# A change to a kernel

A Trainium2 kernel in raw Bass. Each change is traced through the code before it is run; then its result is given, and at the end why.

## The inputs

The reference program's inputs, by name, type and shape:

~~~text
L0_attn_x: float32 [8, 256, 128]
L0_attn_Wq: float32 [16, 64, 128]
L0_attn_Wk: float32 [16, 64, 128]
L0_attn_Wv: float32 [16, 64, 128]
L0_attn_Wo: float32 [128, 1024]
L0_attn_bo: float32 [128]
L0_ffn_Wqkv: float32 [6, 128, 3072]
L0_ffn_q_scale: float32 [6, 64]
L0_ffn_k_scale: float32 [6, 64]
L0_ffn_Wo: float32 [6, 1024, 128]
L0_ffn_ln_g: float32 [6, 128]
L0_ffn_ln_b: float32 [6, 128]
L0_ffn_W1: float32 [6, 128, 682]
L0_ffn_b1: float32 [6, 682]
L0_ffn_W2: float32 [6, 341, 128]
L0_ffn_b2: float32 [6, 128]
L0_c: float32 [8, 128]
L0_wmod: float32 [128, 768]
L1_attn_Wq: float32 [128, 1024]
L1_attn_Wk: float32 [128, 1024]
L1_attn_Wv: float32 [128, 1024]
L1_attn_Wo: float32 [1024, 128]
L1_ffn_w_gate: float32 [352, 128]
L1_ffn_w_up: float32 [352, 128]
L1_ffn_w_down: float32 [128, 352]
L1_c: float32 [8, 128]
L1_wmod: float32 [128, 768]
~~~

## The kernel

This version passes the check below. Parts that the changes do not touch are left out, as marked.

~~~python
from contextlib import ExitStack
import numpy as np
import concourse.bass as bass
from concourse import mybir
ALU = mybir.AluOpType
ACT = mybir.ActivationFunctionType
AX = mybir.AxisListType
F32 = mybir.dt.float32
BF16 = mybir.dt.bfloat16
P = 128
B, S = 8, 256
T = B * S
DH = 64
PAIRS = 8
INNER = PAIRS * P
DEPTH = 6
WIN = 32
FI = 341
FCH = [(0, 128), (128, 128), (256, FI - 256)]
QI = 352
QCH = [(0, 128), (128, 128), (256, QI - 256)]
CH = 512
NCH = T // CH
SC0 = float(np.float32(1.0) / np.float32(0.04))
LN_EPS = 1e-5
NSCALE, NFLOOR, NBIAS = float(2.0 ** 24), float(2.0 ** -62), float(12 * np.log(2.0))
MASKED = -1.0e30
FIRST = 8
C_G, C_B, C_B2, C_B1A, C_B1G, C_QS, C_QSR, C_KS, C_KSR, NV = 0, 1, 2, 3, 6, 9, 10, 11, 12, 13
class Chain:
    def __init__(self, e, sem, base):
        self.e, self.sem, self.base, self.n = e, sem, base, 0
    def __call__(self, instruction):
        self.n += 1
        instruction.then_inc(self.sem, 1)
        self.e.wait_ge(self.sem, self.base + self.n)
def build(nc, xT, cT, wmod, bo, w0, w1, wl, f1, f2, cols, tabs, mask, mats, wgu, wd, out):
    ctx = ExitStack()
    with ctx:
        def sb(name, shape, dt=F32):
            return ctx.enter_context(nc.sbuf_tensor(name, shape, dt))
        def sem(name):
            return ctx.enter_context(nc.semaphore(name))
        X = sb("X", [P, T])
        R = sb("R", [P, T])
        H = sb("H", [P, T])
        WB = sb("WB", [P, 4 * INNER])
        WA = sb("WA", [P, 6 * INNER])
        W1 = sb("W1", [P, 2 * FI])
        W2 = sb("W2", [P, 3, P])
        CO = sb("CO", [P, DEPTH * NV])
        TAB = sb("TAB", [P, 4, S])
        LT = sb("LT", [P, 4, S])
        MSK = sb("MSK", [P, 256])
        MSKB = sb("MSKB", [P, 256], BF16)
        MAT = sb("MAT", [P, 3, P])
        IDB = sb("IDB", [P, P], BF16)
        CT = sb("CT", [P, 2, B])
        CE = sb("CE", [P, 2, B])
        CR = sb("CR", [P, 2, B])
        WM = sb("WM", [P, 2, 6 * P])
        MOD = sb("MOD", [P, 2, 6, B])
        MT = sb("MT", [P, 2, 2, 2, B])
        BO = sb("BO", [P, 2])
        KC = sb("KC", [P, 4])
        xs = sb("xs", [P, S])
        sq = sb("sq", [P, 2, 512])
        t1 = sb("t1", [P, 2, 512])
        t2 = sb("t2", [P, 2, 512])
        rl = sb("rl", [P, 2, 260])
        rn = sb("rn", [P, 2, 260])
        k1 = sb("k1", [P, 2, S])
        qz = sb("qz", [P, 2, 2, S])
        kT = sb("kT", [P, 2, WIN + S])
        vb = sb("vb", [P, PAIRS, 2, P])
        mx = sb("mx", [P, 2, 16])
        sm = sb("sm", [P, 2, 16])
        rq = sb("rq", [P, 2, 4])
        nb = sb("nb", [P, 2, 4])
        rs = sb("rs", [P, 2, 16])
        al = sb("al", [P, 2, 16])
        dl = sb("dl", [P, 2, 16])
        ls = sb("ls", [P, 2, 16])
        wt = sb("wt", [P, 2, 16])
        s1 = sb("s1", [P, 2, 1024])
        pe_ = sb("pe_", [P, 2, 1024])
        pn = sb("pn", [P, 2, 1024])
        pt = sb("pt", [P, 2, 2, 2, S])
        ot = sb("ot", [P, 2, S])
        yr = sb("yr", [P, S])
        xc = sb("xc", [P, T])
        xq = sb("xq", [P, T])
        hg = sb("hg", [P, 2, 3, CH])
        ga = sb("ga", [P, 3, CH])
        WG = sb("WG", [P, 2, 3, P])
        WD = sb("WD", [P, QI])
        WGT = sb("WGT", [P, 2, QI])
        WDT = sb("WDT", [P, 3, P])
        NQ = 2 * QI
        fa, fsn, fx, fc, ft, fh, fg = (WA[:, i * NQ:(i + 1) * NQ] for i in range(7))
        fs = sb("fs", [P, NQ // 16])
        fr = sb("fr", [P, NQ // 16])
        hT = sb("hT", [P, S])
        h3 = sb("h3", [P, 3, S])
        PS = ctx.enter_context(nc.psum_tensor("PS", [P, 8, 512], F32))
        s_in = sem("s_in")
        s_wb = sem("s_wb")
        s_wa = sem("s_wa")
        s_wf = sem("s_wf")
        s_wq = sem("s_wq")
        s_out = sem("s_out")
        s_pass = sem("s_pass")
        s_bar = sem("s_bar")
        s_v = sem("s_v")
        s_cs = sem("s_cs")
        s_cw = sem("s_cw")
        s_cr = sem("s_cr")
        s_c = sem("s_c")
        s_m = sem("s_m")
        s_xs = sem("s_xs")
        s_qk = sem("s_qk")
        s_rot = sem("s_rot")
        s_vp = sem("s_vp")
        s_sq = sem("s_sq")
        s_ssq = sem("s_ssq")
        s_t1 = sem("s_t1")
        s_t2 = sem("s_t2")
        s_ln = sem("s_ln")
        s_rn = sem("s_rn")
        s_add = sem("s_add")
        s_pl = sem("s_pl")
        s_pz = sem("s_pz")
        s_kn = sem("s_kn")
        s_vev = sem("s_vev")
        s_sc = sem("s_sc")
        s_mx = sem("s_mx")
        s_nb = sem("s_nb")
        s_exp = sem("s_exp")
        s_rs = sem("s_rs")
        s_pn = sem("s_pn")
        s_pt = sem("s_pt")
        s_av = sem("s_av")
        s_oev = sem("s_oev")
        s_wo = sem("s_wo")
        s_y = sem("s_y")
        s_res = sem("s_res")
        g_xs = sem("g_xs")
        g_qk = sem("g_qk")
        g_vp = sem("g_vp")
        g_qev = sem("g_qev")
        g_vev = sem("g_vev")
        g_sc = sem("g_sc")
        g_d = sem("g_d")
        g_mx = sem("g_mx")
        g_exp = sem("g_exp")
        g_w = sem("g_w")
        g_pn = sem("g_pn")
        g_tp = sem("g_tp")
        g_pta = sem("g_pta")
        g_ptv = sem("g_ptv")
        g_av = sem("g_av")
        g_oev = sem("g_oev")
        g_wo = sem("g_wo")
        g_y = sem("g_y")
        g_res = sem("g_res")
        n_x = sem("n_x")
        n_mu = sem("n_mu")
        n_xc = sem("n_xc")
        n_sq = sem("n_sq")
        n_var = sem("n_var")
        n_ln = sem("n_ln")
        n_rs = sem("n_rs")
        n_xn = sem("n_xn")
        f_hg = sem("f_hg")
        f_ge = sem("f_ge")
        f_gu = sem("f_gu")
        f_y = sem("f_y")
        f_res = sem("f_res")
        q_pe = sem("q_pe")
        q_act = sem("q_act")
        q_dve = sem("q_dve")
        COUNTERS = [f_ge, f_gu, f_hg, f_res, f_y, g_av, g_d, g_exp, g_mx,
                    g_oev, g_pn, g_pta, g_ptv, g_qev, g_qk, g_res, g_sc, g_tp,
                    g_vev, g_vp, g_w, g_wo, g_xs, n_ln, n_mu, n_rs, n_sq,
                    n_var, n_x, n_xc, n_xn, q_act, q_dve, q_pe, s_add, s_av,
                    s_exp, s_kn, s_ln, s_mx, s_nb, s_oev, s_pl, s_pn, s_pt,
                    s_qk, s_res, s_rn, s_rot, s_rs, s_sc, s_sq, s_ssq, s_t1,
                    s_t2, s_vev, s_vp, s_wo, s_xs]
        ONES, MEAN, IDN = MAT[:, 0, :], MAT[:, 1, :], MAT[:, 2, :]
        def wait_apart(e, sem, value):
            e.wait_ge(sem, value)
            e.sem_inc(s_pass, 1)
        def barrier(e, k):
            e.drain().then_inc(s_bar, 1)
            wait_apart(e, s_bar, (k + 1) * 5)
        LAYER0 = 4
        AFTER = LAYER0 + 3 * DEPTH
        def ln_dve(e, call, src, dst, shift, affine):
# ... lines 199 to 212 left out
            for c in range(NCH):
                a = c * CH
                e.wait_ge(n_rs, FIRST + c0 + (c + 1))
                e.tensor_tensor(xc[:, a:a + CH], xc[:, a:a + CH], xq[:, a:a + CH],
                                ALU.mult).then_inc(n_xn, 1)
                e.wait_ge(n_xn, FIRST + c0 + (c + 1))
                for hb in range(2):
                    g, o = affine(2 * c + hb)
                    e.tensor_scalar(dst[:, a + hb * S:a + hb * S + S], xc[:, a + hb * S:a + hb * S + S],
                                    g, o, ALU.mult, ALU.add)
        def ln_pe(e, call, src, shift, shifts):
            c0 = call * NCH
            for c in range(NCH):
                a = c * CH
                if shift:
                    e.wait_ge(n_x, FIRST + shifts * NCH + (c + 1))
                e.matmul(PS[:, c, :], MEAN, (xq if shift else src)[:, a:a + CH],
                         start=True, stop=True).then_inc(n_mu, 1)
            for c in range(NCH):
                e.wait_ge(n_sq, FIRST + c0 + (c + 1))
                e.matmul(PS[:, 4 + c, :], MEAN, xq[:, c * CH:(c + 1) * CH],
                         start=True, stop=True).then_inc(n_var, 1)
        def ln_act(e, call):
            c0 = call * NCH
            for c in range(NCH):
                a = c * CH
                e.wait_ge(n_xc, FIRST + c0 + (c + 1))
                e.activation(xq[:, a:a + CH], xc[:, a:a + CH], ACT.Square).then_inc(n_sq, 1)
            for c in range(NCH):
                a = c * CH
                e.wait_ge(n_var, FIRST + c0 + (c + 1))
                e.activation(xq[:, a:a + CH], PS[:, 4 + c, :], ACT.Ln, bias=KC[:, 2:3]).then_inc(n_ln, 1)
                e.wait_ge(n_ln, FIRST + c0 + (c + 1))
                e.activation(xq[:, a:a + CH], xq[:, a:a + CH], ACT.Exp, scale=-0.5).then_inc(n_rs, 1)
        NS = PAIRS
        def steps(e, base, stages):
            last = max(lag for _, lag in stages)
            for s in range(NS):
                for stage, lag in stages:
                    if s >= lag:
                        stage(s - lag, base + (s - lag), 0)
            with e.Fori(1, B) as b:
                for s in range(NS):
                    for stage, lag in stages:
                        stage((s - lag) % NS, base + b * NS + (s - lag), b - 1 if s < lag else b)
            for s in range(NS, NS + last):
                for stage, lag in stages:
                    if s - lag < NS:
                        stage(s - lag, base + ((B - 1) * NS + s - lag), B - 1)
        HPV = 5 * INNER
        def local_pe(e, l):
            wait_apart(e, s_wa, (l + 1) * 16)
            def project(t, n, b):
                p = t % 2
                if t == 0:
                    e.wait_ge(s_xs, FIRST + (l * B + b + 1) * 2)
                e.wait_ge(s_t1, FIRST + n - 1)
                w = t * 512
                e.matmul(PS[:, p, 0:S], WA[:, w:w + P], xs[:, :], start=True, stop=True)
                e.matmul(PS[:, p, S:2 * S], WA[:, w + P:w + 2 * P], xs[:, :],
                         start=True, stop=True).then_inc(s_qk, 1)
            def project_more(t, n, b):
                w = t * 512
                e.wait_ge(s_t2, FIRST + n)
                e.matmul(PS[:, 2, 0:S], WA[:, w + 2 * P:w + 3 * P], xs[:, :], start=True, stop=True)
                e.matmul(PS[:, 2, S:2 * S], WA[:, w + 3 * P:w + 4 * P], xs[:, :],
                         start=True, stop=True).then_inc(s_rot, 1)
                e.wait_ge(s_vev, FIRST + n)
                for j in range(2):
                    i = e.matmul(PS[:, 5, j * P:(j + 1) * P], xs[:, j * P:(j + 1) * P],
                                 WA[:, 4 * INNER + t * P:4 * INNER + (t + 1) * P],
                                 start=True, stop=True)
                i.then_inc(s_vp, 1)
            def norms(t, n, b):
                p = t % 2
                e.wait_ge(s_sq, FIRST + n + 1)
                e.wait_ge(s_ln, FIRST + n)
                e.matmul(PS[:, 3, 0:S], ONES, sq[:, p, S:2 * S], start=True, stop=True)
                for j in range(2):
                    i = e.matmul(PS[:, 3, S + 2 * j:S + 2 * j + 2], sq[:, p, j * P:(j + 1) * P],
                                 MAT[:, 0, 0:P:DH], start=True, stop=True)
                i.then_inc(s_ssq, 1)
            def scores(t, n, b):
                p = t % 2
                e.wait_ge(s_exp, FIRST + n)
                e.wait_ge(s_add, FIRST + n + 1)
                e.wait_ge(s_kn, FIRST + n + 1)
                e.matmul(PS[:, 4, 0:256], IDB[:, :], MSKB[:, :], start=True, stop=False,
                         skip_group_check=True)
                for j in range(2):
                    for h in range(2):
                        for u in range(4):
                            w = j * P + u * WIN
                            o = (2 * j + h) * 64
                            i = e.matmul(PS[u * WIN:(u + 1) * WIN, 4, o:o + 64],
                                         qz[:, p, h, w:w + WIN], kT[:, p, w:w + 64],
                                         start=False, stop=(j == h == 1), skip_group_check=True)
                i.then_inc(s_sc, 1)
            def values(t, n, b):
                p = t % 2
                e.wait_ge(s_pt, FIRST + n + 1)
                e.wait_ge(s_oev, FIRST + n)
                for h in range(2):
                    o = PS[h * DH:(h + 1) * DH, 6, :]
                    e.matmul(o[:, 0:S], vb[:, t, 0, h * DH:(h + 1) * DH], pt[:, p, 0, h, :],
                             start=True, stop=False, skip_group_check=True)
                    i = e.matmul(o[:, P:S], vb[:, t, 1, h * DH:(h + 1) * DH],
                                 pt[:, p, 1, h, 0:P], start=False, stop=True, skip_group_check=True)
                i.then_inc(s_av, 1)
            def project_out(t, n, b):
                p = t % 2
                e.wait_ge(s_oev, FIRST + n + 1)
                if t == 0:
                    e.wait_ge(s_res, FIRST + l * B + b)
                i = e.matmul(PS[:, 7, 0:S], WA[:, HPV + t * P:HPV + (t + 1) * P], ot[:, p, :],
                             start=(t == 0), stop=(t == NS - 1))
                i.then_inc(s_wo, 1)
            steps(e, l * (B * NS), [(scores, 2), (project, 0), (project_out, 4), (project_more, 0),
                                    (norms, 0), (values, 3)])
        def local_act(e, l):
            def squares(t, n, b):
                p = t % 2
                e.wait_ge(s_qk, FIRST + n + 1)
                e.wait_ge(s_ssq, FIRST + n - 1)
                e.activation(sq[:, p, :], PS[:, p, :], ACT.Square).then_inc(s_sq, 1)
                e.wait_ge(s_vp, FIRST + n + 1)
                e.wait_ge(s_av, FIRST + n - 7)
                e.activation(vb[:, t, :, :], PS[:, 5, 0:2 * P].rearrange("p (j d) -> p j d", j=2),
                             ACT.Copy).then_inc(s_vev, 1)
            def norms(t, n, b):
                p = t % 2
                e.wait_ge(s_ssq, FIRST + n + 1)
                e.wait_ge(s_rn, FIRST + n)
                e.activation(rl[:, p, :], PS[:, 3, 0:260], ACT.Ln, bias=KC[:, 0:1],
                             scale=NSCALE).then_inc(s_ln, 1)
                e.wait_ge(s_ln, FIRST + n + 1)
                e.wait_ge(s_kn, FIRST + n - 1)
                e.wait_ge(s_nb, FIRST + n - 1)
                e.activation(rn[:, p, :], rl[:, p, :], ACT.Exp, bias=KC[:, 1:2],
                             scale=-0.5).then_inc(s_rn, 1)
            def exps(t, n, b):
                p = t % 2
                e.wait_ge(s_nb, FIRST + n + 1)
                e.wait_ge(s_pn, FIRST + n - 1)
                e.wait_ge(s_rs, FIRST + n - 1)
                for g in range(4):
                    i = e.activation(pe_[:, p, g * 64:(g + 1) * 64], PS[:, 4, g * 64:(g + 1) * 64],
                                     ACT.Exp, bias=nb[:, p, g:g + 1], scale=rq[:, p, g:g + 1],
                                     accum_out=sm[:, p, g:g + 1])
                i.then_inc(s_exp, 1)
            def evac(t, n, b):
                p = t % 2
                e.wait_ge(s_av, FIRST + n + 1)
                e.wait_ge(s_wo, FIRST + n - 1)
                e.activation(ot[:, p, :], PS[:, 6, 0:S], ACT.Copy).then_inc(s_oev, 1)
            steps(e, l * (B * NS), [(evac, 4), (norms, 1), (exps, 2), (squares, 0)])
        def local_dve(e, l, lv, lt_base):
            for i, col in enumerate((C_QS, C_KS, C_QSR, C_KSR)):
                k = e.tensor_scalar(LT[:, i, :], TAB[:, i, :], CO[:, bass.ds(lv + col, 1)], None, ALU.mult)
            k.then_inc(s_v, 1)
            wait_apart(e, s_v, lt_base + l + 1)
            def tokens(t, n, b):
                if t == 0:
                    e.wait_ge(s_vp, FIRST + n)
                    e.tensor_copy(xs[0:DH, :], R[0:DH, bass.ds(b * S, S)]).then_inc(s_xs, 1)
                    e.tensor_copy(xs[DH:P, 1:S], R[DH:P, bass.ds(b * S, S - 1)]).then_inc(s_xs, 1)
            def rotary(t, n, b):
                p = t % 2
                e.wait_ge(s_sq, FIRST + n + 1)
                e.wait_ge(s_add, FIRST + n - 1)
                e.tensor_tensor(t1[:, p, :], PS[:, p, :], LT[:, 0:2, :].rearrange("p a n -> p (a n)"),
                                ALU.mult).then_inc(s_t1, 1)
                e.wait_ge(s_rot, FIRST + n + 1)
                e.tensor_tensor(t2[:, p, :], PS[:, 2, :], LT[:, 2:4, :].rearrange("p a n -> p (a n)"),
                                ALU.mult).then_inc(s_t2, 1)
            def keys(t, n, b):
                p = t % 2
                e.wait_ge(s_rn, FIRST + n + 1)
                e.wait_ge(s_add, FIRST + n + 1)
                e.wait_ge(s_sc, FIRST + n - 1)
                e.scalar_tensor_tensor(out=kT[:, p, WIN:], in0=rn[:, p, 0:S], scalar=1e12,
                                       in1=k1[:, p, :], op0=ALU.min, op1=ALU.mult).then_inc(s_kn, 1)
            def maxima(t, n, b):
                p = t % 2
                e.wait_ge(s_exp, FIRST + n - 1)
                e.tensor_scalar(rq[:, p, :], rn[:, p, S:S + 4], 1e12, None, ALU.min)
                e.wait_ge(s_sc, FIRST + n + 1)
                e.tensor_reduce(mx[:, p, 0:4], PS[:, 4, 0:256].rearrange("p (g k) -> p g k", g=4),
                                AX.X, ALU.max).then_inc(s_mx, 1)
                e.wait_ge(s_mx, FIRST + n + 1)
                e.scalar_tensor_tensor(out=nb[:, p, :], in0=mx[:, p, 0:4], scalar=-1.0,
                                       in1=rq[:, p, :], op0=ALU.mult, op1=ALU.mult).then_inc(s_nb, 1)
            def sums(t, n, b):
                p = t % 2
                e.wait_ge(s_exp, FIRST + n + 1)
                e.wait_ge(s_pn, FIRST + n - 1)
                e.reciprocal(rs[:, p, 0:4], sm[:, p, 0:4]).then_inc(s_rs, 1)
            def turn(t, n, b):
                p = t % 2
                e.wait_ge(s_pn, FIRST + n + 1)
                e.wait_ge(s_av, FIRST + n - 1)
                v = pn[:, p, 0:256].rearrange("p (j h f k) -> p j h f k", j=2, h=2, f=2)
                for u in range(4):
                    a = u * WIN
                    e.transpose(pt[a:a + WIN, p, :, :, a:a + WIN], v[a:a + WIN, :, :, 1, :])
                    if u:
                        e.transpose(pt[a - WIN:a, p, :, :, a:a + WIN], v[a:a + WIN, :, :, 0, :])
                e.transpose(pt[P - WIN:P, p, 0, :, P:P + WIN],
                            v[0:WIN, 1, :, 0, :]).then_inc(s_pt, 1)
            def residual(t, n, b):
                if t == NS - 1:
                    e.wait_ge(s_wo, FIRST + n + 1)
                    e.tensor_tensor(R[:, bass.ds(b * S, S)], PS[:, 7, 0:S], R[:, bass.ds(b * S, S)],
                                    ALU.add).then_inc(s_res, 1)
            steps(e, l * (B * NS), [(tokens, 0), (maxima, 2), (keys, 1), (rotary, 0), (turn, 3),
                                    (sums, 2), (residual, 4)])
        def local_pool(e, l):
            def add(t, n, b):
                p = t % 2
                e.wait_ge(s_t1, FIRST + n + 1)
                e.wait_ge(s_t2, FIRST + n + 1)
                e.wait_ge(s_kn, FIRST + n - 1)
                e.wait_ge(s_sc, FIRST + n - 1)
                e.tensor_tensor(k1[:, p, :], t1[:, p, S:], t2[:, p, S:], ALU.add).then_inc(s_pl, 1)
                for h in range(2):
                    r = slice(h * DH, (h + 1) * DH)
                    i = e.tensor_tensor(qz[r, p, h, :], t1[r, p, 0:S], t2[r, p, 0:S], ALU.add)
                    if h == 0:
                        i.then_inc(s_pl, 1)
                        e.wait_ge(s_pl, FIRST + 2 * n + 2)
                i.then_inc(s_add, 1)
                e.wait_ge(s_add, FIRST + n + 1)
            def divide(t, n, b):
                p = t % 2
                e.wait_ge(s_rs, FIRST + n + 1)
                e.wait_ge(s_pt, FIRST + n - 1)
                e.tensor_tensor(pn[:, p, 0:256].rearrange("p (g k) -> p g k", g=4),
                                pe_[:, p, 0:256].rearrange("p (g k) -> p g k", g=4),
                                rs[:, p, 0:4].rearrange("p (g o) -> p g o", o=1)
                                .broadcast_to([P, 4, 64]), ALU.mult).then_inc(s_pn, 1)
            steps(e, l * (B * NS), [(add, 0), (divide, 2)])
        def block_pe(e, k):
            e.wait_ge(s_wb, (k + 1) * 16)
            def project(t, n, b):
                if t == 0:
                    e.wait_ge(g_xs, FIRST + k * B + b + 1)
                e.wait_ge(g_qev, FIRST + n)
                e.matmul(PS[:, 0, 0:S], WB[:, t * P:(t + 1) * P], xs[:, :], start=True, stop=True)
                e.matmul(PS[:, 0, S:2 * S], WB[:, INNER + t * P:INNER + (t + 1) * P], xs[:, :],
                         start=True, stop=True).then_inc(g_qk, 1)
                e.wait_ge(g_vev, FIRST + n)
                for j in range(2):
                    i = e.matmul(PS[:, 1, j * P:(j + 1) * P], xs[:, j * P:(j + 1) * P],
                                 WB[:, 2 * INNER + t * P:2 * INNER + (t + 1) * P],
                                 start=True, stop=True)
                i.then_inc(g_vp, 1)
            def scores(t, n, b):
                p = t % 2
                e.wait_ge(g_qev, FIRST + n + 1)
                e.wait_ge(g_d, FIRST + n)
                for j in range(2):
                    for h in range(2):
                        i = e.matmul(PS[:, 2 + j, h * S:(h + 1) * S], qz[:, p, h, j * P:(j + 1) * P],
                                     kT[:, p, WIN:], start=True, stop=True)
                i.then_inc(g_sc, 1)
            def turn(t, n, b):
                p = t % 2
                e.wait_ge(g_pn, FIRST + n + 1)
                e.wait_ge(g_pta, FIRST + n)
                e.wait_ge(g_ptv, FIRST + n)
                for h in range(2):
                    for kt in range(2):
                        for j in range(2):
                            o = kt * S + j * P
                            c = (2 * j + h) * S + kt * P
                            i = e.transpose(PS[:, 4 + h, o:o + P], pn[:, p, c:c + P], IDN)
                i.then_inc(g_tp, 1)
            def values(t, n, b):
                p = t % 2
                e.wait_ge(g_pta, FIRST + n + 1)
                e.wait_ge(g_ptv, FIRST + n + 1)
                e.wait_ge(g_oev, FIRST + n)
                for h in range(2):
                    for kt in range(2):
                        i = e.matmul(PS[h * DH:(h + 1) * DH, 6, 0:S],
                                     vb[:, t, kt, h * DH:(h + 1) * DH], pt[:, p, h, kt, :],
                                     start=(kt == 0), stop=(kt == 1), skip_group_check=True)
                i.then_inc(g_av, 1)
            def project_out(t, n, b):
                p = t % 2
                e.wait_ge(g_oev, FIRST + n + 1)
                if t == 0:
                    e.wait_ge(g_res, FIRST + k * B + b)
                i = e.matmul(PS[:, 7, 0:S], WB[:, 3 * INNER + t * P:3 * INNER + (t + 1) * P],
                             ot[:, p, :], start=(t == 0), stop=(t == NS - 1))
                i.then_inc(g_wo, 1)
            steps(e, k * (B * NS), [(values, 5), (project_out, 6), (project, 0), (turn, 4), (scores, 1)])
        def block_act(e, k):
            def evac_qkv(t, n, b):
                p = t % 2
                e.wait_ge(g_qk, FIRST + n + 1)
                e.wait_ge(g_sc, FIRST + n - 1)
                for h in range(2):
                    r = slice(h * DH, (h + 1) * DH)
                    e.activation(qz[r, p, h, :], PS[r, 0, 0:S], ACT.Copy)
                e.activation(kT[:, p, WIN:], PS[:, 0, S:2 * S], ACT.Copy).then_inc(g_qev, 1)
                e.wait_ge(g_vp, FIRST + n + 1)
                e.wait_ge(g_av, FIRST + n - 7)
                e.activation(vb[:, t, :, :], PS[:, 1, 0:2 * P].rearrange("p (j d) -> p j d", j=2),
                             ACT.Copy).then_inc(g_vev, 1)
            def exps(t, n, b):
                p = t % 2
                e.wait_ge(g_d if k else g_mx, FIRST + n + 1)
                e.wait_ge(g_pn, FIRST + n - 1)
                e.wait_ge(g_w, FIRST + n - 1)
                if k == 0:
                    for g in range(4):
                        i = e.activation(pe_[:, p, g * S:(g + 1) * S], s1[:, p, g * S:(g + 1) * S],
                                         ACT.Exp, bias=nb[:, p, g:g + 1], scale=SC0,
                                         accum_out=sm[:, p, g:g + 1])
                    i.then_inc(g_exp, 1)
                else:
                    e.activation(al[:, p, 4:16], dl[:, p, 4:16], ACT.Exp, scale=DH ** -0.5)
                    e.activation(pe_[:, p, :], s1[:, p, :], ACT.Exp,
                                 scale=DH ** -0.5).then_inc(g_exp, 1)
            def evac_pt(t, n, b):
                p = t % 2
                e.wait_ge(g_tp, FIRST + n + 1)
                e.wait_ge(g_av, FIRST + n - 1)
                e.activation(pt[:, p, 0, :, :].rearrange("p a n -> p (a n)"), PS[:, 4, :],
                             ACT.Copy).then_inc(g_pta, 1)
                if k:
                    e.activation(pt[:, p, 1, :, :].rearrange("p a n -> p (a n)"), PS[:, 5, :],
                                 ACT.Copy).then_inc(g_ptv, 1)
            def evac_o(t, n, b):
                p = t % 2
                e.wait_ge(g_av, FIRST + n + 1)
                e.wait_ge(g_wo, FIRST + n - 1)
                e.activation(ot[:, p, :], PS[:, 6, 0:S], ACT.Copy).then_inc(g_oev, 1)
            def tokens(t, n, b):
                if t == 0:
                    e.wait_ge(g_vp, FIRST + n)
                    e.activation(xs[:, :], H[:, bass.ds(b * S, S)], ACT.Copy).then_inc(g_xs, 1)
            steps(e, k * (B * NS), [(tokens, 0), (evac_o, 5), (evac_qkv, 0), (exps, 2), (evac_pt, 4)])
        def block_dve(e, k):
            SOFT, WGHT = (2, 4), (0, 13)
            before = k * B * NS
            def soft(t, n, b):
                p = t % 2
                chain = Chain(e, s_cs, before * SOFT[0] + (n - before) * SOFT[k])
                e.wait_ge(g_sc, FIRST + n + 1)
                e.wait_ge(g_exp, FIRST + n - 1)
                if k == 0:
                    sv = PS[:, 2:4, :]
                    s1v = s1[:, p, :].rearrange("p (a n) -> p a n", a=2)
                    chain(e.tensor_scalar(s1v, sv, 0.0, -1.0e9, ALU.is_equal, ALU.mult))
                    e.tensor_tensor(s1v, sv, s1v, ALU.add).then_inc(g_d, 1)
                    e.wait_ge(g_d, FIRST + n + 1)
                    chain(e.tensor_reduce(mx[:, p, 0:4], s1[:, p, :].rearrange("p (g q) -> p g q", g=4),
                                          AX.X, ALU.max))
                    e.tensor_scalar(nb[:, p, :], mx[:, p, 0:4], -SC0, None, ALU.mult).then_inc(g_mx, 1)
                else:
                    for j in range(2):
# ... lines 576 to 592 left out
            def weights(t, n, b):
# ... lines 594 to 600 left out
                chain(e.tensor_reduce(ls[:, p, :].rearrange("p (k g) -> p g k", k=4),
                                      pe_[:, p, :].rearrange("p (g k q) -> p g k q", g=4, k=4),
                                      AX.X, ALU.add))
                for i in range(1, 4):
                    c, c1 = slice(4 * i, 4 * i + 4), slice(4 * i - 4, 4 * i)
                    chain(e.tensor_tensor(sm[:, p, c], al[:, p, c], ls[:, p, c1], ALU.mult))
                    chain(e.tensor_tensor(ls[:, p, c], ls[:, p, c], sm[:, p, c], ALU.add))
                chain(e.reciprocal(wt[:, p, :], ls[:, p, :]))
                for i in (2, 1, 0):
# ... lines 610 to 617 left out
            def evac_pt(t, n, b):
                p = t % 2
                e.wait_ge(g_tp, FIRST + n + 1)
                e.wait_ge(g_av, FIRST + n - 1)
                e.tensor_copy(pt[:, p, 1, :, :].rearrange("p a n -> p (a n)"),
                              PS[:, 5, :]).then_inc(g_ptv, 1)
            def residual(t, n, b):
                if t == NS - 1:
                    e.wait_ge(g_wo, FIRST + n + 1)
                    Chain(e, s_cr, k * B + b)(
                        e.tensor_scalar(yr[:, :], PS[:, 7, 0:S], BO[:, k:k + 1],
                                        MOD[:, k, 2, bass.ds(b, 1)], ALU.add, ALU.mult))
                    e.tensor_tensor(X[:, bass.ds(b * S, S)], X[:, bass.ds(b * S, S)], yr[:, :],
                                    ALU.add).then_inc(g_res, 1)
            steps(e, k * (B * NS), [(weights, 3), (soft, 1)] + [(evac_pt, 4)] * (k == 0) + [(residual, 6)])
        def block_pool(e, k):
            def divide(t, n, b):
                p = t % 2
                e.wait_ge(g_w, FIRST + n + 1)
                e.wait_ge(g_tp, FIRST + n - 1)
                if k == 0:
                    v = [a[:, p, :].rearrange("p (g q) -> p g q", g=4) for a in (pn, pe_)]
                    f = rs[:, p, 0:4].rearrange("p (g o) -> p g o", o=1).broadcast_to([P, 4, S])
                else:
                    v = [a[:, p, :].rearrange("p (g k q) -> p g k q", g=4, k=4) for a in (pn, pe_)]
                    f = wt[:, p, :].rearrange("p (k g o) -> p g k o", k=4, o=1).broadcast_to([P, 4, 4, 64])
                e.tensor_tensor(v[0], v[1], f, ALU.mult).then_inc(g_pn, 1)
            steps(e, k * (B * NS), [(divide, 3)])
        def ffn_pe(e, l):
            e.wait_ge(s_wf, (l + 1) * 48)
            def hidden(c):
                for i, (o, w) in enumerate(FCH):
                    if c:
                        e.wait_ge(f_gu, FIRST + l * 12 + (c - 1) * 3 + i + 1)
                    x = H[:, c * CH:(c + 1) * CH]
                    e.matmul(PS[0:w, 2 * i, :], W1[:, o:o + w], x, start=True, stop=True)
                    e.matmul(PS[0:w, 2 * i + 1, :], W1[:, FI + o:FI + o + w], x,
                             start=True, stop=True).then_inc(f_hg, 1)
            def down(c):
                e.wait_ge(f_gu, FIRST + l * 12 + 3 * (c + 1))
                if c >= 2:
                    e.wait_ge(f_res, FIRST + l * 4 + c - 1)
                for i, (o, w) in enumerate(FCH):
                    j = e.matmul(PS[:, 6 + c % 2, :], W2[0:w, i, :], hg[0:w, c % 2, i, :],
                                 start=(i == 0), stop=(i == 2))
                j.then_inc(f_y, 1)
# ... lines 664 to 668 left out
        def ffn_act(e, l, lv):
            for c in range(NCH):
                for i, (o, w) in enumerate(FCH):
                    if c:
                        e.wait_ge(f_gu, FIRST + l * 12 + (c - 1) * 3 + i + 1)
                    wait_apart(e, f_hg, FIRST + l * 12 + 3 * c + i + 1)
                    e.activation(ga[0:w, i, :], PS[0:w, 2 * i + 1, :], ACT.Gelu,
                                 bias=CO[0:w, bass.ds(lv + C_B1G + i, 1)]).then_inc(f_ge, 1)
        def ffn_dve(e, l, lv):
            def residual(c):
                e.wait_ge(f_y, FIRST + l * 4 + c + 1)
                r = R[:, c * CH:(c + 1) * CH]
                e.scalar_tensor_tensor(out=r, in0=PS[:, 6 + c % 2, :], scalar=CO[:, bass.ds(lv + C_B2, 1)],
                                       in1=r, op0=ALU.add, op1=ALU.add).then_inc(f_res, 1)
            for c in range(NCH):
                for i, (o, w) in enumerate(FCH):
# ... lines 685 to 687 left out
                    e.scalar_tensor_tensor(out=hg[0:w, c % 2, i, :], in0=PS[0:w, 2 * i, :],
                                           scalar=CO[0:w, bass.ds(lv + C_B1A + i, 1)], in1=ga[0:w, i, :],
                                           op0=ALU.add, op1=ALU.mult).then_inc(f_gu, 1)
                if c:
                    residual(c - 1)
            residual(NCH - 1)
        def quantize(e, chain, r, x, out, n):
            a, c, t = fa[0:r, 0:n], fc[0:r, 0:n], ft[0:r, 0:n]
            sc, rc = fs[0:r, 0:n // 16], fr[0:r, 0:n // 16]
            def blocks(v):
                return v.rearrange("p (b q) -> p b q", q=16)
            def spread(v):
                return v.rearrange("p (b o) -> p b o", o=1).broadcast_to([r, n // 16, 16])
# ... lines 701 to 705 left out
            chain(e.tensor_tensor(blocks(a), blocks(a), spread(rc), ALU.mult))
            e.tensor_scalar(c, a, 0.25, None, ALU.is_gt)
            chain(e.tensor_scalar(t, a, 5.0, 2.0, ALU.is_gt, ALU.mult))
            for m, v in ((0.75, c), (2.5, t), (1.25, c), (3.5, t), (1.75, c)):
                chain(e.scalar_tensor_tensor(out=v, in0=a, scalar=m, in1=v, op0=ALU.is_gt, op1=ALU.add))
            chain(e.scalar_tensor_tensor(out=c, in0=c, scalar=0.5, in1=t, op0=ALU.mult, op1=ALU.add))
            chain(e.scalar_tensor_tensor(out=c, in0=fsn[0:r, 0:n], scalar=-1.0, in1=c,
                                         op0=ALU.add, op1=ALU.mult))
            return e.tensor_tensor(blocks(out), blocks(c), spread(sc), ALU.mult)
        QC = 13
        W_TILES = [(k, i, w) for k in range(2) for i, (o, w) in enumerate(QCH)]
        def fp4w_dve(e):
            chain = Chain(e, s_v, W_CHAIN0)
            for k, i, w in W_TILES:
                quantize(e, chain, w, WG[0:w, k, i, :], WG[0:w, k, i, :], P).then_inc(q_dve, 1)
                e.wait_ge(q_dve, FIRST + 3 * k + i + 1)
            quantize(e, chain, P, WD[:, :], WD[:, :], QI).then_inc(q_dve, 1)
            e.wait_ge(q_dve, FIRST + 7)
            assert chain.n == 7 * QC
        def fp4w_pe(e):
            for k, i, w in W_TILES:
                e.wait_ge(q_dve, FIRST + 3 * k + i + 1)
                o = QCH[i][0]
                e.transpose(PS[:, k, o:o + w], WG[0:w, k, i, :], MAT[0:w, 2, 0:w]).then_inc(q_pe, 1)
            e.wait_ge(q_dve, FIRST + 7)
            for i, (o, w) in enumerate(QCH):
                e.transpose(PS[0:w, 2, i * P:(i + 1) * P], WD[:, o:o + w], IDN).then_inc(q_pe, 1)
        def fp4w_act(e):
            e.wait_ge(q_pe, FIRST + 9)
            e.activation(WGT[:, :, :], PS[:, 0:2, 0:QI], ACT.Copy)
            for i, (o, w) in enumerate(QCH):
                j = e.activation(WDT[0:w, i, :], PS[0:w, 2, i * P:(i + 1) * P], ACT.Copy)
            j.then_inc(q_act, 1)
# ... lines 739 to 784 left out
        def fp4_dve(e):
            with e.Fori(0, B) as b:
# ... lines 787 to 796 left out
                e.scalar_tensor_tensor(out=x, in0=PS[:, 7, 0:S], scalar=MOD[:, 1, 5, bass.ds(b, 1)],
                                       in1=x, op0=ALU.mult, op1=ALU.add).then_inc(q_dve, 1)
                assert chain.n == 2 * QC + 1
        M_CHAIN = 8
# ... lines 801 to 821 left out
            def ffn_weights(l):
                e.dma_start(W1[:, :], f1[bass.ds(l, 1)].rearrange("l p n -> (l p) n")).then_inc(s_wf, 16)
                e.dma_start(W2[:, 0:2, :], f2[bass.ds(l, 1), 0:256, :]
                            .rearrange("l (i p) n -> (l p) i n", p=P)).then_inc(s_wf, 16)
                e.dma_start(W2[0:FI - 256, 2, :], f2[bass.ds(l, 1), 256:FI, :]
                            .rearrange("l p n -> (l p) n")).then_inc(s_wf, 16)
# ... lines 828 to 877 left out
        def _(e):
            e.preload_act_table_set("natural_log_exp_and_others")
            e.wait_ge(s_in, 16 * 10)
            e.activation(CE[:, :, :], CT[:, :, :], ACT.Exp, scale=-1.0).then_inc(s_c, 1)
            barrier(e, 0)
            ln_act(e, 0)
# ... lines 884 to 931 left out
        def _(e):
            def mod(k, scale, offset):
                return lambda b: (MOD[:, k, scale, b:b + 1], MOD[:, k, offset, b:b + 1])
            e.memset(BO[:, 1:2], 0.0)
            for i, v in enumerate((NFLOOR, NBIAS, LN_EPS)):
# ... lines 937 to 941 left out
            e.wait_ge(s_c, 1)
            chain(e.tensor_scalar(CE[:, :, :], CE[:, :, :], 1.0, None, ALU.add))
            chain(e.reciprocal(CR[:, :, :], CE[:, :, :]))
            e.tensor_tensor(CE[:, :, :], CT[:, :, :], CR[:, :, :], ALU.mult).then_inc(s_m, 1)
            e.wait_ge(s_m, 2)
            chain(e.tensor_copy(MOD[:, :, :, :].rearrange("p k j b -> p k (j b)"), PS[:, 0:2, 0:6 * B]))
            for j in (1, 4):
                e.tensor_scalar(MOD[:, :, j, :], MOD[:, :, j, :], 1.0, None, ALU.add)
            for i, j in enumerate((2, 5)):
                g = MOD[:, :, j, :]
                sg, ab = MT[:, 0, i, :, :], MT[:, 1, i, :, :]
                e.tensor_scalar(sg, g, 0.0, 2.0, ALU.is_ge, ALU.mult)
                chain(e.scalar_tensor_tensor(out=ab, in0=g, scalar=-1.0, in1=g, op0=ALU.mult, op1=ALU.max))
                e.tensor_scalar(sg, sg, -1.0, None, ALU.add)
                chain(e.tensor_scalar(ab, ab, 0.25, None, ALU.max))
                i = e.tensor_tensor(g, sg, ab, ALU.mult)
            chain(i)
# ... lines 959 to 975 left out
            for b in range(B):
                x = X[:, b * S:(b + 1) * S]
                e.scalar_tensor_tensor(out=x, in0=R[:, b * S:(b + 1) * S], scalar=MOD[:, 0, 5, b:b + 1],
                                       in1=x, op0=ALU.mult, op1=ALU.add)
            barrier(e, AFTER)
            ln_dve(e, DEPTH + 2, X, H, False, mod(1, 1, 0))
# ... lines 982 to 989 left out
def _tables():
    half = np.arange(0, DH, 2, dtype=np.float32)
    inv = (np.float32(1.0) / np.float32(10000.0) ** (half / np.float32(DH))).astype(np.float32)
    tok = np.arange(S, dtype=np.float32)
    freq = np.concatenate([tok[:, None] * inv[None, :]] * 2, -1)
    base = ((half + np.float32(0.4 * DH)) / np.float32(1.4 * DH)).astype(np.float32)
    scale = (base[None, :] ** ((tok - S // 2) / (WIN // 2))[:, None]).astype(np.float32)
    scale = np.concatenate([scale, scale], -1)
    cos, sin = np.cos(freq), np.sin(freq)
    sign = np.where(np.arange(DH) < DH // 2, -1.0, 1.0).astype(np.float32)
    qk = np.float32(8.0)
    tabs = [cos * scale * qk, cos / scale, sin * scale * sign * qk, sin / scale * sign]
    return np.stack([np.tile(t.T, (2, 1)) for t in tabs], 1).astype(np.float32)
def _mask():
    i, j = np.arange(WIN)[:, None], np.arange(2 * WIN)[None, :]
    band = np.where((j < i) | (j > i + WIN), MASKED, 0.0)
    m = np.zeros((4, WIN, 2, 2, 2 * WIN), np.float32)
    m[:] = band[None, :, None, None, :]
    m[0, :, 0, :, :WIN] = MASKED
    return m.reshape(P, 256)
def _mats():
    ones = np.kron(np.eye(2), np.ones((DH, DH)))
    return np.stack([ones, np.full((P, P), 1.0 / P), np.eye(P)], 1).astype(np.float32)
def kernel(**inputs):
# ... lines 1014 to 1016 left out
    def chunks(w):
        return w.reshape(-1, P, w.shape[-1]).transpose(1, 0, 2).reshape(P, -1)
# ... lines 1019 to 1022 left out
    both = np.stack([qk, qk[:, :, :, :, :, ::-1]], 2).transpose(0, 1, 4, 2, 3, 5, 6, 7)
# ... lines 1024 to 1043 left out
    args = [nc.dram_tensor(k, v.shape, mybir.dt.from_np(v.dtype), kind="ExternalInput").ap()
            for k, v in arrays.items()]
    o = nc.dram_tensor("out_x", (P, T), F32, kind="ExternalOutput").ap()
# ... lines 1047 to 1051 left out
~~~

## The check

Each version is built for the chip and then run in the instruction-level simulator with its race detector on. The run must end, and the outputs must be finite and agree with the reference within bounds. A version can fail by a data race, a semaphore race, a deadlock, NaN or inf, wrong values, a read of memory that it has not written, or a refusal by the build. The simulator fills memory that was never written with NaN and refuses most reads of bytes that still belong to an earlier tile.

## Change 1, to the kernel above

~~~diff
--- before.py
+++ after.py
@@ -75,7 +75,7 @@
         vb = sb("vb", [P, PAIRS, 2, P])
         mx = sb("mx", [P, 2, 16])
         sm = sb("sm", [P, 2, 16])
-        rq = sb("rq", [P, 2, 4])
+        rq = sb("rq", [P, 4, 4])
         nb = sb("nb", [P, 2, 4])
         rs = sb("rs", [P, 2, 16])
         al = sb("al", [P, 2, 16])
@@ -327,14 +327,15 @@
                 i = e.matmul(PS[:, 7, 0:S], WA[:, HPV + t * P:HPV + (t + 1) * P], ot[:, p, :],
                              start=(t == 0), stop=(t == NS - 1))
                 i.then_inc(s_wo, 1)
-            steps(e, l * (B * NS), [(scores, 2), (project, 0), (project_out, 4), (project_more, 0),
-                                    (norms, 0), (values, 3)])
+            steps(e, l * (B * NS), [(values, 6), (project, 0), (project_more, 0), (scores, 2),
+                                    (norms, 0), (project_out, 7)])
         def local_act(e, l):
             def squares(t, n, b):
                 p = t % 2
                 e.wait_ge(s_qk, FIRST + n + 1)
                 e.wait_ge(s_ssq, FIRST + n - 1)
                 e.activation(sq[:, p, :], PS[:, p, :], ACT.Square).then_inc(s_sq, 1)
+            def evac_v(t, n, b):
                 e.wait_ge(s_vp, FIRST + n + 1)
                 e.wait_ge(s_av, FIRST + n - 7)
                 e.activation(vb[:, t, :, :], PS[:, 5, 0:2 * P].rearrange("p (j d) -> p j d", j=2),
@@ -347,7 +348,6 @@
                              scale=NSCALE).then_inc(s_ln, 1)
                 e.wait_ge(s_ln, FIRST + n + 1)
                 e.wait_ge(s_kn, FIRST + n - 1)
-                e.wait_ge(s_nb, FIRST + n - 1)
                 e.activation(rn[:, p, :], rl[:, p, :], ACT.Exp, bias=KC[:, 1:2],
                              scale=-0.5).then_inc(s_rn, 1)
             def exps(t, n, b):
@@ -357,7 +357,7 @@
                 e.wait_ge(s_rs, FIRST + n - 1)
                 for g in range(4):
                     i = e.activation(pe_[:, p, g * 64:(g + 1) * 64], PS[:, 4, g * 64:(g + 1) * 64],
-                                     ACT.Exp, bias=nb[:, p, g:g + 1], scale=rq[:, p, g:g + 1],
+                                     ACT.Exp, bias=nb[:, p, g:g + 1], scale=rq[:, t % 4, g:g + 1],
                                      accum_out=sm[:, p, g:g + 1])
                 i.then_inc(s_exp, 1)
             def evac(t, n, b):
@@ -365,7 +365,7 @@
                 e.wait_ge(s_av, FIRST + n + 1)
                 e.wait_ge(s_wo, FIRST + n - 1)
                 e.activation(ot[:, p, :], PS[:, 6, 0:S], ACT.Copy).then_inc(s_oev, 1)
-            steps(e, l * (B * NS), [(evac, 4), (norms, 1), (exps, 2), (squares, 0)])
+            steps(e, l * (B * NS), [(evac, 7), (norms, 1), (exps, 3), (squares, 0), (evac_v, 0)])
         def local_dve(e, l, lv, lt_base):
             for i, col in enumerate((C_QS, C_KS, C_QSR, C_KSR)):
                 k = e.tensor_scalar(LT[:, i, :], TAB[:, i, :], CO[:, bass.ds(lv + col, 1)], None, ALU.mult)
@@ -378,30 +378,33 @@
                     e.tensor_copy(xs[DH:P, 1:S], R[DH:P, bass.ds(b * S, S - 1)]).then_inc(s_xs, 1)
             def rotary(t, n, b):
                 p = t % 2
-                e.wait_ge(s_sq, FIRST + n + 1)
+                e.wait_ge(s_qk, FIRST + n + 1)
                 e.wait_ge(s_add, FIRST + n - 1)
                 e.tensor_tensor(t1[:, p, :], PS[:, p, :], LT[:, 0:2, :].rearrange("p a n -> p (a n)"),
                                 ALU.mult).then_inc(s_t1, 1)
+            def rotary_more(t, n, b):
+                p = t % 2
                 e.wait_ge(s_rot, FIRST + n + 1)
                 e.tensor_tensor(t2[:, p, :], PS[:, 2, :], LT[:, 2:4, :].rearrange("p a n -> p (a n)"),
                                 ALU.mult).then_inc(s_t2, 1)
             def keys(t, n, b):
                 p = t % 2
                 e.wait_ge(s_rn, FIRST + n + 1)
+                e.wait_ge(s_exp, FIRST + n - 3)
+                e.tensor_scalar(rq[:, t % 4, :], rn[:, p, S:S + 4], 1e12, None, ALU.min)
                 e.wait_ge(s_add, FIRST + n + 1)
                 e.wait_ge(s_sc, FIRST + n - 1)
                 e.scalar_tensor_tensor(out=kT[:, p, WIN:], in0=rn[:, p, 0:S], scalar=1e12,
                                        in1=k1[:, p, :], op0=ALU.min, op1=ALU.mult).then_inc(s_kn, 1)
             def maxima(t, n, b):
                 p = t % 2
-                e.wait_ge(s_exp, FIRST + n - 1)
-                e.tensor_scalar(rq[:, p, :], rn[:, p, S:S + 4], 1e12, None, ALU.min)
                 e.wait_ge(s_sc, FIRST + n + 1)
                 e.tensor_reduce(mx[:, p, 0:4], PS[:, 4, 0:256].rearrange("p (g k) -> p g k", g=4),
                                 AX.X, ALU.max).then_inc(s_mx, 1)
                 e.wait_ge(s_mx, FIRST + n + 1)
+                e.wait_ge(s_exp, FIRST + n - 1)
                 e.scalar_tensor_tensor(out=nb[:, p, :], in0=mx[:, p, 0:4], scalar=-1.0,
-                                       in1=rq[:, p, :], op0=ALU.mult, op1=ALU.mult).then_inc(s_nb, 1)
+                                       in1=rq[:, t % 4, :], op0=ALU.mult, op1=ALU.mult).then_inc(s_nb, 1)
             def sums(t, n, b):
                 p = t % 2
                 e.wait_ge(s_exp, FIRST + n + 1)
@@ -424,8 +427,8 @@
                     e.wait_ge(s_wo, FIRST + n + 1)
                     e.tensor_tensor(R[:, bass.ds(b * S, S)], PS[:, 7, 0:S], R[:, bass.ds(b * S, S)],
                                     ALU.add).then_inc(s_res, 1)
-            steps(e, l * (B * NS), [(tokens, 0), (maxima, 2), (keys, 1), (rotary, 0), (turn, 3),
-                                    (sums, 2), (residual, 4)])
+            steps(e, l * (B * NS), [(tokens, 0), (sums, 4), (maxima, 3), (rotary, 0), (turn, 5),
+                                    (rotary_more, 0), (keys, 1), (residual, 7)])
         def local_pool(e, l):
             def add(t, n, b):
                 p = t % 2
@@ -450,7 +453,7 @@
                                 pe_[:, p, 0:256].rearrange("p (g k) -> p g k", g=4),
                                 rs[:, p, 0:4].rearrange("p (g o) -> p g o", o=1)
                                 .broadcast_to([P, 4, 64]), ALU.mult).then_inc(s_pn, 1)
-            steps(e, l * (B * NS), [(add, 0), (divide, 2)])
+            steps(e, l * (B * NS), [(add, 1), (divide, 4)])
         def block_pe(e, k):
             e.wait_ge(s_wb, (k + 1) * 16)
             def project(t, n, b):
~~~

### Trace

1. Hunks in order:
 - `rq` goes from [P,2,4] to [P,4,4], 32 bytes more per partition.
 - `local_pe` lags: values 6, project 0, project_more 0, scores 2, norms 0, project_out 7.
 - `squares` is split; `evac_v` takes the s_vp/s_av waits and writes `vb` from bank 5.
 - ACT `norms` loses its s_nb wait.
 - `exps` reads `rq[:, t % 4]`.
 - ACT lags: evac 7, norms 1, exps 3, squares 0, evac_v 0.
 - `rotary` waits on s_qk instead of s_sq; `rotary_more` takes bank 2 and `t2`.
 - The `rq` write moves from `maxima` to `keys`, with a wait `s_exp, FIRST + n - 3`; the s_exp wait in `maxima` moves below the reduce.
 - DVE lags: sums 4, maxima 3, rotary 0, turn 5, rotary_more 0, keys 1, residual 7.
 - Pool lags: add 1, divide 4.

2. `steps` with lag 7: the first pass skips s < 7. The loop uses `(s - lag) % NS` with b-1 for s < lag. The tail runs s = 8..14 while `s - lag < NS`. For project_out the pairs run n = 0; then s = 0, b = 1 gives t = 1, n = 1; the tail ends at s = 14 with t = 7, n = 63. Each n occurs once, since 7 < 8.

3. Does the order deadlock? In slot s, PE runs values(s-6), which needs turn(s-6) (DVE slot s-1) and evac(s-7) (the first ACT stage of slot s, needing values(s-7) from slot s-1). project(s) needs rotary(s-2). project_more(s) needs rotary_more(s-1) and evac_v(s-1). scores(s-2) needs exps(s-3), keys(s-2) and add(s-2). exps(s-3) sits in ACT slot s behind norms(s-1), and needs maxima(s-3), which needs scores(s-3) from PE slot s-1. PE norms(s) needs squares(s), which needs only project(s), already issued in that slot. project_out(s-7) needs evac(s-7). On PE and ACT every requirement points backwards.

4. DVE slot s: sums(s-4) needs exps(s-4), ACT slot s-1. rotary(s) needs project(s), which stands before scores on PE. turn(s-5) needs divide(s-5), Pool slot s-1, and values(s-7). rotary_more(s) needs project_more(s). keys(s-1) needs ACT norms(s-1), add(s-1), exps(s-5) and scores(s-3). add(s-1) needs rotary_more(s-1), keys(s-3) and scores(s-3), all earlier. divide(s-4) needs sums(s-4) and turn(s-6). At t = 0, tokens needs project_more(s-1), and project_out(n) needs the residual of n-1, DVE slot s-1. No cycle is found.

5. Is `rq` overwritten early? keys(n) writes slot t % 4, last used by n-4. `e.wait_ge(s_exp, FIRST + n - 3)` means exps through n-4 are done: for n = 4, count 1, so exps(0). nb(n-4) was issued before on DVE, and exps(n-4) had to wait for its s_nb. For the read, nb(n) runs two slots after the write, and `e.wait_ge(s_mx, FIRST + n + 1)` follows a later DVE instruction's completion on a FIFO engine. exps(n) receives it through s_nb. The index agrees across batches since 8 is a multiple of 4.

6. ACT norms lost `s_nb, FIRST + n - 1`. That wait guarded `rn[:, p, S:S+4]` against `maxima`. Its reader is now the `rq` instruction in keys(n-2), before the increment of s_kn in the same stage, and `e.wait_ge(s_kn, FIRST + n - 1)` covers keys(n-2). `nb` itself is guarded in `maxima` by `s_exp, FIRST + n - 1`, before the `nb` write. The mx reduce touches only DVE-owned `mx`.

7. Other double buffers at the larger lags. `pe_`: exps(n) waits for divide(n-2). `sm`: the s_rs wait covers sums(n-2). `pn`: divide(n) waits for turn(n-2). `pt`: turn(n) waits for values(n-2). `ot`: evac(n) waits for project_out(n-2). `vb` has eight slots; evac_v(n) waits `s_av, FIRST + n - 7`, so values(n-8) is done, and values(n-8) runs in slot n-2. Could values(63) read `vb` before evac_v(63)? exps(63) follows evac_v(63) on ACT, and s_pt descends from exps(63). These are ordered.

8. `t1` and `t2`: rotary(n) waits for add(n-2), and rotary_more follows it on the same queue, so `t2` has the same guard. `k1` and `qz`: add(n) waits for keys(n-2) and scores(n-2). `sq`: squares(n) waits for PE norms(n-2).

9. The removed s_sq wait in `rotary`: can project(n+2) overwrite bank p before squares(n) has read it? project waits only `s_t1, FIRST + n - 1`, which no longer implies squares. But PE ran norms(n) earlier, with `e.wait_ge(s_sq, FIRST + n + 1)`. So the write after read is still ordered.

10. What about the two reads themselves? squares(n) is `e.activation(sq[:, p, :], PS[:, p, :], ACT.Square)` after `s_qk, FIRST + n + 1`. rotary(n) is `e.tensor_tensor(t1[:, p, :], PS[:, p, :], ...)` after the same value. Both take all 128 partitions and all 512 columns of bank p. In the earlier version `s_sq, FIRST + n + 1` put rotary behind squares.

11. Does another wait order them? At n = 0, squares waits s_qk ≥ 9 and s_ssq ≥ 7, and the latter holds at once if the counters start at FIRST. rotary waits s_qk ≥ 9 and s_add ≥ 7. Both start on the same matmul completion. At n = 20, exps(17) before squares waits for s_nb of maxima(17), which stands just before rotary(20) on DVE; that orders maxima, not rotary. s_add concerns add(18). Nothing orders the pair in either direction.

12. Does read against read count? The Trainium skill's PSUM page states that two engines on one bank and quadrant at once raise `PSUM_COLLISION`, with ScalarE read against VectorE read included, and that colliding readers mostly get wrong data. Every quadrant of bank p is shared here. A detector limited to pairs with a write would let it pass, which is the main doubt.

13. Remaining banks: bank 4 goes maxima, s_nb, exps, s_exp, scores. Bank 5 is held by s_vev, bank 2 by s_t2, bank 3 by s_ln, bank 6 by s_oev and bank 7 by s_res. Each has one reading engine at a time. `t % 4` is a Python index, and the operand types are unchanged.

14. Weighing: dependencies, slots and counts close. The one open place is the unordered ACT and DVE read of bank p, met from the first pair of the first layer. The forecast is a PSUM bank conflict, with a pass as the alternative if reads against reads are not counted.

Verdict before the run: it fails with a data race (chance of passing: 40 in 100).

### Result

The version failed with a data race.

~~~text
PsumBankConflict: PSUM bank conflict (core 0): DVE READ(PS) and the earlier Activation READ(PS) both use PSUM bank 0, partitions 0-31, and nothing orders them: the earlier instruction is Activation instruction #674 and engine DVE is only synchronized with Activation instructions through #673.
Prior Instruction I-2870 : ACT Activation wait:S[s_ssq]>=R[Activation_tmp_2867] out=[dt.float32@sq_set:[[1024, 128], [1, 512]]] in=[dt.float32@PS_set:[[4096, 128], [1, 512]], 0, 1, 0] func=ActivationFunctionType.Square  update:S[s_sq]++1
Current Instruction I-5007 : DVE TensorTensor wait:S[s_add]>=R[DVE_tmp_5004] out=[dt.float32@t1_set:[[1024, 128], [1, 512]]] in=[dt.float32@PS_set:[[4096, 128], [1, 512]], dt.float32@LT_set:[[1024, 128], [1, 512]]] op=AluOpType.mult  update:S[s_t1]++1
~~~

## Trying a fix

Steps 10 to 12 found this fault: the DVE READ is `rotary`, waiting on s_add, and Activation #674 is `squares`, updating s_sq. DVE is synchronized only through #673. The removed `s_sq` wait can return; waiting there keeps the new lags and the `rotary_more` split.

~~~diff
--- before.py
+++ after.py
@@ -379,5 +379,5 @@
             def rotary(t, n, b):
                 p = t % 2
-                e.wait_ge(s_qk, FIRST + n + 1)
+                e.wait_ge(s_sq, FIRST + n + 1)
                 e.wait_ge(s_add, FIRST + n - 1)
                 e.tensor_tensor(t1[:, p, :], PS[:, p, :], LT[:, 0:2, :].rearrange("p a n -> p (a n)"),
~~~

The `s_sq` count n + 1 orders `rotary` behind `squares` on the same bank, and implies `s_qk`. The new risk is a deadlock: squares(s) stands behind exps(s-3), which needs maxima(s-3), but that stage precedes rotary(s) on DVE. norms(s-1) and evac(s-7) need only earlier slots. Other banks have one reader at a time. A hidden second fault is the remaining doubt, and it weighs little. Chance of passing: 92 in 100.

The patched version passed the check.

The pass confirms that the restored `s_sq` wait orders the pair and that the stages still run to the end; the patched version was not run on a chip. It cures the fault and gives up only the start of `rotary` before `squares` completes, keeping the new lags, the four `rq` slots and both splits. The code also allows the reverse order: `squares` could wait for `s_t1` of the same pair. That form was not run.

## Why change 1 failed

The rule, that two reads of one bank and quadrant by two engines need an order, comes from the message and from the Trainium skill's PSUM page. Before the change, the wait of `rotary` on the completion of `squares` supplied that order. By that page, a run on a chip would raise the error where the two reads overlap and mostly read wrong data.

The trace in hindsight. Steps 10 and 11 decided it, and both hold.

Step 3 is false in "which needs only project(s)": `squares` also waits `s_ssq, FIRST + n - 1`, that is `norms(n-2)`, and stands behind `exps(s-3)` on ACT. Both wait only for work that precedes in the order, so no cycle follows.

Step 6 is false in "touches only DVE-owned `mx`": the reduce also reads `PS[:, 4, 0:256]`. That read is safe, because `scores(n)` waits `s_exp, FIRST + n`, so `exps(n-1)` has left bank 4.

Step 9's "project waits only" leaves out the `s_xs` wait at t = 0; its conclusion stands, because it rests on PE `norms(n)`.

The first result settles step 12's doubt: the detector counts a read against a read. The pass of the patched version shows no second fault behind the first. The trace leaned on left-out lines only for the counters starting at FIRST, which step 11 marks with an "if".

To carry over. When a wait is moved to an earlier semaphore so that ScalarE and VectorE can start together, check whether both touch the same PSUM bank and quadrant: two reads conflict there too, so some wait must still order one after the other's completion.
